# A change to a kernel

A Trainium2 kernel in Tile for eight cores. Each change is traced through the code before it is run; then its result is given, and at the end why.

## The inputs

From the reference program:

~~~python
kernel_name = 'mk_flamingo_gated_d1_seqx_r4_2bcc33'
~~~

The reference program's inputs, by name, type and shape, before any split over the cores:

~~~text
x: bfloat16 [8, 256, 512]
ctx_2048: bfloat16 [8, 256, 512]
mask_Bx1x2048_fk1: bfloat16 [8, 1, 512]
g_xattn: bfloat16 [1]
g_ffn: bfloat16 [1]
L0_xattn_Wq: bfloat16 [256, 256]
L0_xattn_bq: bfloat16 [256]
L0_xattn_Wk: bfloat16 [256, 256]
L0_xattn_bk: bfloat16 [256]
L0_xattn_Wv: bfloat16 [256, 256]
L0_xattn_bv: bfloat16 [256]
L0_ffn_Wr: bfloat16 [32, 512]
L0_ffn_U: bfloat16 [32, 512, 16]
L0_ffn_V: bfloat16 [32, 16, 512]
L0_ffn_attr: bfloat16 [32, 32]
L0_ffn_Wa: bfloat16 [1, 32]
~~~

## The kernel

This version passes the check below.

~~~python
from concourse import bass, mybir
from concourse.libnrt import PhysicalAddress
from concourse.masks import make_identity
from concourse.replica_groups import get_dma_mask_from_physical
import concourse.tile as tile
F32 = mybir.dt.float32
BF16 = mybir.dt.bfloat16
ALU = mybir.AluOpType
ACTF = mybir.ActivationFunctionType
ET = mybir.EngineType
AX = mybir.AxisListType
R8 = ("core_a", "core_b", "hbm")
T = 512
EPS = 1e-5
def input_shard_spec():
    return {
        "x": (R8, None, None),
        "ctx_2048": (R8, None, None),
        "mask_Bx1x2048_fk1": (R8, None, None),
    }
def logical_to_phys(logical, node):
    for k in range(128):
        pa = PhysicalAddress.from_phys(k, node_id=node)
        if pa.to_logical() == logical:
            return pa
    raise AssertionError(logical)
def kernel(tc: tile.TileContext, ins: dict, outs: list) -> None:
    nc = tc.nc
    x_d, c_d, m_d = ins["x"], ins["ctx_2048"], ins["mask_Bx1x2048_fk1"]
    out = outs[0]
    V, G, S, P = nc.vector, nc.gpsimd, nc.scalar, nc.tensor
    FG = [(0, 128), (128, 64), (192, 64)]
    with (
        tc.sbuf_pool(name="const", bufs=1) as cp,
        tc.sbuf_pool(name="work", bufs=2) as wp,
        tc.sbuf_pool(name="epool", bufs=6) as ep,
        tc.psum_pool(name="ps_s", bufs=3) as ps_s,
        tc.psum_pool(name="ps_acc", bufs=1) as ps_acc,
        tc.psum_pool(name="ps_w", bufs=1) as ps_w,
    ):
        x_sb = cp.tile([128, 2, T], BF16, name="x_sb")
        ctx_sb = cp.tile([128, 2, T], BF16, name="ctx_sb")
        w_sb = cp.tile([128, 3, 2, 256], BF16, name="w_sb")
        nc.sync.dma_start(out=x_sb[:, 0], in_=x_d[0, 0:128, :])
        S.dma_start(out=x_sb[:, 1], in_=x_d[0, 128:256, :])
        nc.sync.dma_start(out=w_sb[:, 0], in_=ins["L0_xattn_Wk"].rearrange("(a p) c -> p a c", p=128))
        S.dma_start(out=w_sb[:, 1], in_=ins["L0_xattn_Wq"].rearrange("(a p) c -> p a c", p=128))
        nc.sync.dma_start(out=ctx_sb[:], in_=c_d[0].rearrange("(a p) t -> p a t", p=128))
        S.preload_act_table_set("natural_log_exp_and_others")
        nc.sync.dma_start(out=w_sb[:, 2], in_=ins["L0_xattn_Wv"].rearrange("(a p) c -> p a c", p=128))
        ident = cp.tile([128, 128], BF16, name="ident")
        ones = cp.tile([128, 128], BF16, name="ones")
        bpad = cp.tile([1, 2, 16, 32], BF16, name="bpad")
        wT = cp.tile([128, 2, 2, 16, 32], BF16, name="wT")
        V.memset(bpad[:], 0.0)
        V.memset(ones[:], 1.0)
        V.memset(bpad[:, 0, :, 16:17], 1.0)
        V.memset(bpad[:, 1, :, 17:18], 999424.0)
        V.memset(wT[:], 0.0)
        eps_t = cp.tile([128, 1], F32, name="eps_t")
        V.memset(eps_t[:], EPS)
        ones_t = cp.tile([128, 128], BF16, name="ones_t")
        V.memset(ones_t[:], 1.0 / T)
        mhalf = cp.tile([128, 1], F32, name="mhalf")
        V.memset(mhalf[:], -0.5)
        bvb = cp.tile([128, 256], BF16, name="bvb")
        msk = cp.tile([128, 4], BF16, name="msk")
        gg = cp.tile([128, 2], BF16, name="gg")
        for bi, nm in enumerate(("L0_xattn_bk", "L0_xattn_bq")):
            G.dma_start(out=bpad[:, bi, :, 0:16], in_=ins[nm].rearrange("(o h d) -> o h d", o=1, d=16))
        G.affine_select(ident[:], ones[:], [[-1, 128]], ALU.is_equal, 0.0, base=0, channel_multiplier=1)
        G.dma_start(out=msk[:], in_=m_d[0, 0].rearrange("(p c) -> p c", c=4))
        G.dma_start(out=bvb[:], in_=ins["L0_xattn_bv"].rearrange("(o c) -> o c", o=1).broadcast_to([128, 256]))
        G.dma_start(out=gg[:, 0:1], in_=ins["g_xattn"].rearrange("(o c) -> o c", o=1).broadcast_to([128, 1]))
        G.dma_start(out=gg[:, 1:2], in_=ins["g_ffn"].rearrange("(o c) -> o c", o=1).broadcast_to([128, 1]))
        wr_sb = cp.tile([32, T], BF16, name="wr_sb")
        nc.sync.dma_start(out=wr_sb[:], in_=ins["L0_ffn_Wr"][:, :])
        attr_sb = cp.tile([32, 32], BF16, name="attr_sb")
        nc.sync.dma_start(out=attr_sb[:], in_=ins["L0_ffn_attr"][:, :])
        wa_sb = cp.tile([32, 1], BF16, name="wa_sb")
        nc.sync.dma_start(out=wa_sb[:], in_=ins["L0_ffn_Wa"].rearrange("o a -> a o"))
        xg = []
        for g, (lo, n) in enumerate(FG[0:2]):
            xt = cp.tile([n, T], BF16, name=f"xg{g}")
            nc.sync.dma_start(out=xt[:], in_=x_d[0, lo : lo + n, :])
            xg.append(xt)
        u_sb = cp.tile([128, 32, 64], BF16, name="u_sb")
        nc.sync.dma_start(out=u_sb[:], in_=ins["L0_ffn_U"].rearrange("s (p c) r -> p s (c r)", c=4))
        v_sb = cp.tile([128, 4, T], BF16, name="v_sb")
        for qq in range(4):
            nc.sync.dma_start(
                out=v_sb[32 * qq : 32 * qq + 32],
                in_=ins["L0_ffn_V"].rearrange("s (m q) h -> q s m h", q=4)[qq],
            )
        st = cp.tile([128, 2, V.BN_STATS_DIM], F32, name="st")
        mv = cp.tile([128, 2, 2], F32, name="mv")
        xn = cp.tile([128, 2, T], BF16, name="xn")
        rstd = cp.tile([128, 2], F32, name="rstd")
        wvT = cp.tile([128, 2, 256], BF16, name="wvT")
        bias = cp.tile([128, 8], F32, name="bias")
        kT = cp.tile([128, 4, T], BF16, name="kT")
        qT = cp.tile([128, 4, T], BF16, name="qT")
        vaug = cp.tile([128, 4, 16, 17], BF16, name="vaug")
        def w_half(wi, o, pool, tag, eng):
            pt = pool.tile([128, 2, 128], BF16, name="pt", tag=tag)
            for a in range(2):
                P.transpose(pt[:, a], w_sb[:, wi, o, a * 128 : (a + 1) * 128], ident[:])
            eng(wT[:, wi, :, 8 * o : 8 * o + 8, 0:16], pt[:].rearrange("p a (h d) -> p a h d", d=16))
        def project(i, which, pool, tag, act=False):
            src = ctx_sb if which == 0 else xn
            dst = kT if which == 0 else qT
            pp = pool.tile([128, T], F32, name="pp", tag=tag)
            for a in range(2):
                P.matmul(
                    pp[:],
                    wT[:, which, a].rearrange("p h d -> p (h d)")[:, i * 128 : (i + 1) * 128],
                    src[:, a],
                    start=a == 0,
                    stop=a == 1,
                )
            kq[i, which] = pp
            if act is not None:
                evac_kq(i, which, act)
        kq = {}
        def evac_kq(i, which, act):
            pp = kq.pop((i, which))
            dst = kT if which == 0 else qT
            o = dst[:, i].rearrange("k (c p) -> k c p", c=4)
            r = pp[:].rearrange("k (p c) -> k c p", c=4)
            b = bias[:, 4 * which + i : 4 * which + i + 1]
            if act == "split":
                S.activation(o[:, 0:2], r[:, 0:2], ACTF.Identity, bias=b)
                V.tensor_scalar(o[:, 2:4], r[:, 2:4], b, None, ALU.add)
            elif act:
                S.activation(o, r, ACTF.Identity, bias=b)
            else:
                V.tensor_scalar(o, r, b, None, ALU.add)
        def v_weights(pool, tag):
            pt = pool.tile([128, 2, 256], BF16, name="ptv", tag=tag)
            for a in range(2):
                for o in range(2):
                    P.transpose(pt[:, a, o * 128 : (o + 1) * 128], w_sb[:, 2, o, a * 128 : (a + 1) * 128], ident[:])
            V.tensor_copy(wvT[:], pt[:])
        bvm = cp.tile([128, 4, 256], BF16, name="bvm")
        def project_v():
            pp = ps_s.tile([128, 4, 256], F32, name="ppv", tag="sp")
            for c in range(4):
                for a in range(2):
                    P.matmul(
                        pp[:, c],
                        ctx_sb[:, a].rearrange("k (p c) -> k c p", c=4)[:, c],
                        wvT[:, a],
                        start=a == 0,
                        stop=a == 1,
                    )
            return pp
        def evac_v(pp):
            for c in range(4):
                V.scalar_tensor_tensor(
                    vaug[:, c, :, 0:16],
                    pp[:, c].rearrange("p (h d) -> p h d", d=16),
                    msk[:, c : c + 1],
                    bvm[:, c].rearrange("p (h d) -> p h d", d=16),
                    ALU.mult,
                    ALU.add,
                )
        tg = cp.tile([128, 2], F32, name="tg")
        tmg = cp.tile([128, 4], F32, name="tmg")
        def gates():
            V.tensor_scalar(tg[:], tg[:], 1.0, None, ALU.add)
            V.reciprocal(tg[:], tg[:])
            V.tensor_scalar(tg[:], tg[:], -2.0, 1.0, ALU.mult, ALU.add)
            V.tensor_scalar(tmg[:], msk[:], tg[:, 0:1], None, ALU.mult)
        xc = cp.tile([128, 2, T], BF16, name="xc")
        xcT = cp.tile([128, 4, 256], BF16, name="xcT")
        wrT = cp.tile([128, 4, 32], BF16, name="wrT")
        aw = cp.tile([128, 32], F32, name="aw")
        def prep_x():
            pt = ps_w.tile([128, 2, 4, 128], BF16, name="ptx", tag="w")
            for a in range(2):
                for c in range(4):
                    P.transpose(pt[:, a, c], xc[:, a].rearrange("k (p c) -> k c p", c=4)[:, c], ident[:])
            for a in range(2):
                V.tensor_copy(xcT[:, :, a * 128 : (a + 1) * 128], pt[:, a])
        def prep_router():
            pt = ps_w.tile([128, 5, 32], BF16, name="ptr", tag="w")
            for c in range(4):
                P.transpose(pt[:, c], wr_sb[:].rearrange("k (p c) -> k c p", c=4)[:, c], ident[0:32, 0:32])
            P.transpose(pt[0:32, 4], attr_sb[:], ident[0:32, 0:32])
            V.tensor_copy(wrT[:], pt[:, 0:4])
            atT = cp.tile([32, 32], BF16, name="atT")
            V.tensor_copy(atT[:], pt[0:32, 4])
            war = cp.tile([32, 128], BF16, name="war")
            V.tensor_copy(war[:], wa_sb[:].broadcast_to([32, 128]))
            pz = ps_w.tile([128, 32], F32, name="pz", tag="w")
            P.matmul(pz[:], war[:], atT[:], start=True, stop=True)
            awl = cp.tile([128, 32], F32, name="awl")
            V.tensor_copy(awl[:], pz[:])
            S.activation(aw[:], awl[:], ACTF.Exp, scale=-1.0)
        def router_gate():
            V.tensor_scalar(aw[:], aw[:], 1.0, None, ALU.add)
            V.reciprocal(aw[:], aw[:])
        uc = cp.tile([128, 4, T], BF16, name="uc")
        def prep_u(c):
            V.tensor_copy(
                uc[:, c].rearrange("p (r s) -> p r s", r=16),
                u_sb[:, :, c * 16 : (c + 1) * 16].rearrange("p s r -> p r s"),
            )
        at_t = [cp.tile([128, 4, n], BF16, name=f"at{g}") for g, (lo, n) in enumerate(FG)]
        x2_t = [cp.tile([128, 4, n], BF16, name=f"x2_{g}") for g, (lo, n) in enumerate(FG)]
        xz_t = [cp.tile([128, 4, n], BF16, name=f"xz{g}") for g, (lo, n) in enumerate(FG)]
        sq_t = [cp.tile([128, 4, n], BF16, name=f"sq{g}") for g, (lo, n) in enumerate(FG)]
        GRP = [(0, 0), (0, 64), (1, 0), (2, 0)]
        lands = [cp.tile([n, 8, T], BF16, name=f"land{g}") for g, (lo, n) in enumerate(FG)]
        with tc.collective(
            replica_groups=[list(range(8))], shared_outs=[l[:] for l in lands], sems=3
        ) as cc:
            es = {}
            accs = {}
            def burst(n, hold=False):
                i, c = divmod(n, 4)
                held = None
                for pair in range(2):
                    sp = ps_s.tile([128, 2, T], F32, name="sp", tag="sp")
                    for jj in range(2):
                        j = pair * 2 + jj
                        P.matmul(
                            sp[:, jj],
                            kT[32 * j : 32 * j + 32, i, c * 128 : (c + 1) * 128],
                            qT[32 * j : 32 * j + 32, i, :],
                            start=True,
                            stop=True,
                        )
                    e = ep.tile([128, 2, T], BF16, name="e")
                    es[n, pair] = e
                    def act(e=e, sp=sp):
                        S.activation(e[:], sp[:], ACTF.Exp, scale=0.25)
                    if hold and pair == 1:
                        held = act
                    else:
                        act()
                return held
            def pv(n, pair):
                i, c = divmod(n, 4)
                first = c == 0 and pair == 0
                if first:
                    accs[i] = ps_acc.tile([128, T], F32, name="acc", tag="acc")
                av = accs[i][:, 0:272].rearrange("p (c h e) -> p c h e", c=4, h=4)
                e = es.pop((n, pair))
                for jj in range(2):
                    j = pair * 2 + jj
                    for tcn in range(4):
                        P.matmul(
                            av[:, tcn, j],
                            e[:, jj, tcn * 128 : (tcn + 1) * 128],
                            vaug[:, c, 4 * i + j],
                            start=first and jj == 0 and tcn == 0,
                            stop=pair == 1 and c == 3 and jj == 1 and tcn == 3,
                            skip_group_check=True,
                        )
            def normalise(i, last):
                g, off = GRP[i]
                av = accs[i][:, 0:272].rearrange("p (c h e) -> p c h e", c=4, h=4)
                at, x2 = (t[:, :, off : off + 64] for t in (at_t[g], x2_t[g]))
                r = wp.tile([128, 4, 4], F32, name="r")
                V.tensor_scalar(r[:], av[:, :, :, 16], 1e-36, None, ALU.max)
                V.reciprocal(r[:], r[:])
                V.tensor_tensor(r[:], r[:], tmg[:].unsqueeze(2).broadcast_to([128, 4, 4]), ALU.mult)
                V.tensor_tensor(
                    at.rearrange("p c (h d) -> p c h d", d=16),
                    av[:, :, :, 0:16],
                    r[:].unsqueeze(3).broadcast_to([128, 4, 4, 16]),
                    ALU.mult,
                )
                E = V if last else G
                E.tensor_tensor(x2, at, xcT[:, :, 64 * i : 64 * i + 64], ALU.add)
            def ffn(g):
                lo, n = FG[g]
                last = g == 2
                at, x2, xz, sq = at_t[g], x2_t[g], xz_t[g], sq_t[g]
                def bank(shape, nm):
                    if last:
                        return ps_s.tile(shape, F32, name=nm, tag="sp")
                    return ps_w.tile(shape, F32, name=nm, tag="w")
                def attn_back(dst, start):
                    for c in range(4):
                        P.matmul(
                            dst.rearrange("k (p c) -> k c p", c=4)[:, c], at[:, c], ident[:], start=start and c == 0,
                            stop=not start and c == 3, skip_group_check=True,
                        )
                if last:
                    stt = bank([128, T], "stt")[:]
                    hub = bank([128, T], "hub")[:]
                else:
                    stt = hub = bank([128, T], "stt")[:]
                mean, sc, ss = stt[:, 0:n], stt[0:n, 128:160], stt[0:n, 160:161]
                if n == 64:
                    hu = hub[:, 192:448].rearrange("k (m t) -> k m t", m=4)
                for c in range(4):
                    P.matmul(mean, ones_t[:], at[:, c], start=c == 0, stop=c == 3)
                V.tensor_tensor(xz[:], x2[:], mean.unsqueeze(1).broadcast_to([128, 4, n]), ALU.subtract)
                V.tensor_tensor(sq[:], xz[:], xz[:], ALU.mult)
                if not last:
                    yield
                for c in range(4):
                    P.matmul(sc, xz[:, c], wrT[:, c], start=c == 0, stop=c == 3)
                for c in range(4):
                    P.matmul(ss, sq[:, c], ones_t[:, 0:1], start=c == 0, stop=c == 3)
                if n == 128:
                    scs = wp.tile([n, 33], F32, name=f"scs{g}")
                    V.tensor_copy(scs[:], stt[0:n, 128:161])
                    sc, ss = scs[:, 0:32], scs[:, 32:33]
                def hidden(hu, ms=range(4)):
                    for m in ms:
                        for c in range(4):
                            P.matmul(
                                hu[:, m],
                                uc[:, c, m * 128 : (m + 1) * 128],
                                xz[:, c],
                                start=c == 0,
                                stop=c == 3,
                            )
                if last:
                    hidden(hu)
                rs = wp.tile([n, 1], F32, name=f"rs{g}")
                if last:
                    S.activation(rs[:], ss, ACTF.Ln, bias=eps_t[0:n])
                    S.activation(rs[:], rs[:], ACTF.Exp, scale=-0.5)
                else:
                    var = wp.tile([n, 1], F32, name=f"var{g}")
                    V.tensor_scalar(var[:], ss, EPS, None, ALU.add)
                    G.tensor_tensor(rs[:], var[:], mhalf[0:n], ALU.pow)
                m8 = wp.tile([n, 8], F32, name=f"m8{g}")
                V.max(m8[:], sc)
                d = wp.tile([n, 32], F32, name=f"d{g}")
                V.tensor_scalar(d[:], sc, m8[:, 0:1], None, ALU.subtract)
                p = wp.tile([n, 32], F32, name=f"p{g}")
                z = wp.tile([n, 1], F32, name=f"z{g}")
                S.activation(p[:], d[:], ACTF.Exp, scale=rs[:], accum_out=z[:])
                hus = wp.tile([128, 4, n], BF16, name=f"hus{g}")
                if not last:
                    yield
                    if n == 128:
                        hu = bank([128, 4, n], "hu")[:]
                        hidden(hu, range(2))
                        yield
                        hidden(hu, range(2, 4))
                    else:
                        hidden(hu)
                V.tensor_copy(hus[:], hu)
                if last:
                    gx = hub[:, 448 : 448 + n]
                    xa = ps_acc.tile([n, T], F32, name="xa", tag="acc")[:]
                    P.matmul(xa, ident[:, 64:128], x_sb[:, 1], start=True, stop=False, skip_group_check=True)
                    attn_back(xa, False)
                    xs = wp.tile([n, T], F32, name=f"xs{g}")
                    S.copy(xs[:], xa)
                elif n == 64:
                    yield
                mp = wp.tile([n, 4, 32], BF16, name=f"mp{g}")
                s2 = wp.tile([n, 1], F32, name=f"s2{g}")
                ga = wp.tile([n, 1], F32, name=f"ga{g}")
                junk = wp.tile([n, 32], F32, name=f"junk{g}")
                hg = wp.tile([128, 4, n], BF16, name=f"hg{g}")
                V.scalar_tensor_tensor(
                    mp[:],
                    sc.unsqueeze(1).broadcast_to([n, 4, 32]),
                    m8[:, 1:2],
                    p[:].unsqueeze(1).broadcast_to([n, 4, 32]),
                    ALU.is_ge,
                    ALU.mult,
                    accum_out=s2[:],
                )
                def expand(src):
                    P.matmul(gx, src[:].rearrange("k q s -> k (q s)"), ident[0:n, 0:n], start=True, stop=True)
                    V.tensor_tensor(hg[:], gx.unsqueeze(1).broadcast_to([128, 4, n]), hus[:], ALU.mult)
                if last:
                    expand(mp)
                V.scalar_tensor_tensor(junk[:], mp[:, 0], 4.0, aw[0:n], ALU.mult, ALU.mult, accum_out=ga[:])
                rr = wp.tile([n, 1], F32, name=f"rr{g}")
                co = wp.tile([n, 1], F32, name=f"co{g}")
                rt = wp.tile([n, 1], F32, name=f"rt{g}")
                V.scalar_tensor_tensor(rr[:], z[:], 4e-8, s2[:], ALU.mult, ALU.add)
                V.tensor_tensor(rt[:], rs[:], tg[0:n, 1:2], ALU.mult)
                V.reciprocal(rr[:], rr[:])
                V.tensor_tensor(rt[:], rt[:], rr[:], ALU.mult)
                V.scalar_tensor_tensor(co[:], ga[:], 0.8, rr[:], ALU.mult, ALU.mult)
                V.scalar_tensor_tensor(co[:], co[:], 3.6, rt[:], ALU.add, ALU.mult)
                if not last:
                    mpc = wp.tile([n, 4, 32], BF16, name=f"mpc{g}")
                    V.tensor_scalar(mpc[:], mp[:], co[:], None, ALU.mult)
                    yield
                    gx = bank([128, n], "gx")[:]
                    expand(mpc)
                    yield
                y = bank([n, T], "y")
                yo = wp.tile([n, T], BF16, name=f"yo{g}")
                if not last:
                    attn_back(y[:], True)
                for m in range(4):
                    P.matmul(y[:], hg[:, m], v_sb[:, m], start=last and m == 0, stop=m == 3, skip_group_check=True)
                if last:
                    V.scalar_tensor_tensor(yo[:], y[:], co[:], xs[:], ALU.mult, ALU.add)
                else:
                    V.tensor_tensor(yo[:], y[:], xg[g][:], ALU.add)
                send(g, yo)
            def send(g, yo):
                lo, n = FG[g]
                sem = cc.sems[g]
                for arm in tc.SwitchCoreId([ET.Pool, ET.SP], n=128):
                    base = arm.logical - arm.logical % 8
                    rank = arm.logical % 8
                    pas = [logical_to_phys(base + r, arm.node_id_4) for r in range(8)]
                    masks = [get_dma_mask_from_physical(pa.phys, pas[0].phys) for pa in pas]
                    if rank:
                        cc.remote_dma(
                            lands[g][:, rank],
                            yo[:],
                            remote_sem=sem,
                            pid=pas[0].pnc,
                            routing_id=pas[0].rid,
                            dma_engine_mask=masks[rank],
                        )
                    else:
                        if g == 0:
                            cc.wait_entry_barrier(synchronizes=[l[:] for l in lands])
                        nc.sync.dma_start(out=out[0, lo : lo + n, :], in_=yo[:])
                        cc.wait_inc(sem, sum(bin(m).count("1") for m in masks[1:]), acquire=[lands[g][:]])
                        nc.sync.dma_start(
                            out=out[1:8, lo : lo + n, :].rearrange("b t h -> t b h"), in_=lands[g][:, 1:8]
                        )
            with tc.manual_schedule(engines={ET.PE, ET.DVE, ET.Activation}):
                warm = ps_w.tile([128, T], F32, name="warm", tag="w")
                def warm_up(k):
                    for _ in range(k):
                        P.matmul(warm[:, 0:128], ones[:], ones[:], start=True, stop=True)
                warm_up(26)
                V.bn_stats(st[:, 0], x_sb[:, 0])
                V.bn_stats(st[:, 1], x_sb[:, 1])
                for a in range(2):
                    V.bn_aggr(mv[:, a], st[:, a : a + 1])
                S.activation(rstd[:], mv[:, :, 1], ACTF.Ln, bias=eps_t[:])
                S.activation(rstd[:], rstd[:], ACTF.Exp, scale=-0.5)
                w_half(0, 0, ps_s, "sp", V.tensor_copy)
                w_half(1, 0, ps_s, "sp", S.copy)
                warm_up(4)
                for a in range(2):
                    V.tensor_scalar(xn[:, a], x_sb[:, a], mv[:, a, 0:1], rstd[:, a : a + 1], ALU.subtract, ALU.mult)
                project(0, 0, ps_s, "sp", act=None)
                warm_up(2)
                bps = ps_acc.tile([128, 8], F32, name="bps", tag="acc")
                for n in range(8):
                    P.matmul(
                        bps[:, n : n + 1],
                        bpad[:, n // 4].rearrange("o h d -> o (h d)")[:, (n % 4) * 128 : (n % 4 + 1) * 128],
                        ones[0:1, 0:1],
                        start=True,
                        stop=True,
                    )
                S.copy(bias[:], bps[:])
                evac_kq(0, 0, False)
                project(0, 1, ps_s, "sp", act=True)
                v_weights(ps_w, "w")
                for c in range(4):
                    G.tensor_copy(vaug[:, c, :, 16], msk[:, c : c + 1].broadcast_to([128, 16]))
                    V.tensor_scalar(bvm[:, c], bvb[:], msk[:, c : c + 1], None, ALU.mult)
                burst(0)
                ppv = project_v()
                w_half(0, 1, ps_w, "w", V.tensor_copy)
                w_half(1, 1, ps_acc, "acc", V.tensor_copy)
                evac_v(ppv)
                for a in range(2):
                    V.tensor_scalar(xc[:, a], x_sb[:, a], mv[:, a, 0:1], None, ALU.subtract)
                def dummy(k):
                    wd = ps_w.tile([128, T], F32, name="wd", tag="w")
                    for _ in range(k):
                        P.matmul(wd[:], ident[:], x_sb[:, 0], start=True, stop=True)
                gens = {}
                def step(g):
                    def run():
                        if g not in gens:
                            gens[g] = ffn(g)
                        next(gens[g], None)
                    return run
                def proj(i, w):
                    return lambda: project(i, w, ps_w, "w")
                def u(c):
                    return lambda: prep_u(c)
                def gate_exp():
                    S.activation(tg[:], gg[:], ACTF.Exp, scale=2.0)
                fill = {
                    0: [proj(1, 0), gate_exp],
                    1: [proj(1, 1)],
                    2: [prep_x, gates],
                    3: [lambda: dummy(1), prep_router, u(0), u(1)],
                    4: [proj(2, 0)],
                    5: [proj(2, 1), u(2)],
                    6: [proj(3, 0), router_gate, u(3)],
                    7: [proj(3, 1)],
                    8: [lambda: dummy(2)],
                    9: [step(0), lambda: dummy(1)],
                    10: [step(0)],
                    11: [step(0)],
                    13: [step(1)],
                    14: [step(1)],
                    15: [step(1)],
                }
                late = {8: [step(0)], 9: [step(0)], 10: [step(0)], 12: [step(1)], 13: [step(1)], 14: [step(1)]}
                for n in range(16):
                    held = burst(n + 1, hold=n in (9, 13)) if n < 15 else None
                    edge = n > 0 and n % 4 == 0
                    if edge:
                        pv(n - 1, 1)
                        normalise(n // 4 - 1, False)
                    for f in fill.get(n, []):
                        f()
                    if held:
                        held()
                    if n > 1 and n % 4 == 1:
                        pv(n - 1, 0)
                    if n > 0 and not edge:
                        pv(n - 1, 1)
                    if not edge:
                        pv(n, 0)
                    for f in late.get(n, []):
                        f()
                pv(15, 1)
                normalise(3, True)
                step(2)()
~~~

## The check

Each version is built for the chip and then run in the instruction-level simulator with its race detector on. The run must end, and the outputs must be finite and agree with the reference within bounds. A version can fail by a data race, a semaphore race, a deadlock, NaN or inf, wrong values, a read of memory that it has not written, or a refusal by the build. The simulator fills memory that was never written with NaN and refuses most reads of bytes that still belong to an earlier tile. Tile gives a tile its slot at its first write; tiles of one tag take their slots in the order in which the code first writes them, while other ready work may be reordered; a deadlock over slots is found when the kernel is built.

## Change 1, to the kernel above

~~~diff
--- before.py
+++ after.py
@@ -80,7 +80,7 @@
         wa_sb = cp.tile([32, 1], BF16, name="wa_sb")
         nc.sync.dma_start(out=wa_sb[:], in_=ins["L0_ffn_Wa"].rearrange("o a -> a o"))
         xg = []
-        for g, (lo, n) in enumerate(FG[0:2]):
+        for g, (lo, n) in enumerate(FG[0:1]):
             xt = cp.tile([n, T], BF16, name=f"xg{g}")
             nc.sync.dma_start(out=xt[:], in_=x_d[0, lo : lo + n, :])
             xg.append(xt)
@@ -217,11 +217,14 @@
         ) as cc:
             es = {}
             accs = {}
-            def burst(n, hold=False):
+            def burst(n, hold=False, pre=0):
                 i, c = divmod(n, 4)
                 held = None
                 for pair in range(2):
                     sp = ps_s.tile([128, 2, T], F32, name="sp", tag="sp")
+                    if pair == 0:
+                        for _ in range(pre):
+                            P.matmul(sp[:, 0], ident[:], x_sb[:, 0], start=True, stop=True)
                     for jj in range(2):
                         j = pair * 2 + jj
                         P.matmul(
@@ -272,7 +275,7 @@
                     r[:].unsqueeze(3).broadcast_to([128, 4, 4, 16]),
                     ALU.mult,
                 )
-                E = V if last else G
+                E = V if i >= 2 else G
                 E.tensor_tensor(x2, at, xcT[:, :, 64 * i : 64 * i + 64], ALU.add)
             def ffn(g):
                 lo, n = FG[g]
@@ -334,19 +337,18 @@
                 V.max(m8[:], sc)
                 d = wp.tile([n, 32], F32, name=f"d{g}")
                 V.tensor_scalar(d[:], sc, m8[:, 0:1], None, ALU.subtract)
+                if not last:
+                    yield
                 p = wp.tile([n, 32], F32, name=f"p{g}")
                 z = wp.tile([n, 1], F32, name=f"z{g}")
                 S.activation(p[:], d[:], ACTF.Exp, scale=rs[:], accum_out=z[:])
                 hus = wp.tile([128, 4, n], BF16, name=f"hus{g}")
+                if g == 1:
+                    yield
                 if not last:
-                    yield
                     if n == 128:
                         hu = bank([128, 4, n], "hu")[:]
-                        hidden(hu, range(2))
-                        yield
-                        hidden(hu, range(2, 4))
-                    else:
-                        hidden(hu)
+                    hidden(hu)
                 V.tensor_copy(hus[:], hu)
                 if last:
                     gx = hub[:, 448 : 448 + n]
@@ -355,7 +357,7 @@
                     attn_back(xa, False)
                     xs = wp.tile([n, T], F32, name=f"xs{g}")
                     S.copy(xs[:], xa)
-                elif n == 64:
+                elif g == 0:
                     yield
                 mp = wp.tile([n, 4, 32], BF16, name=f"mp{g}")
                 s2 = wp.tile([n, 1], F32, name=f"s2{g}")
@@ -395,12 +397,18 @@
                     yield
                 y = bank([n, T], "y")
                 yo = wp.tile([n, T], BF16, name=f"yo{g}")
-                if not last:
+                if g == 1:
+                    P.matmul(y[:], ident[:, 0:64], x_sb[:, 1], start=True, stop=False, skip_group_check=True)
+                    attn_back(y[:], False)
+                    yield
+                elif g == 0:
                     attn_back(y[:], True)
                 for m in range(4):
                     P.matmul(y[:], hg[:, m], v_sb[:, m], start=last and m == 0, stop=m == 3, skip_group_check=True)
                 if last:
                     V.scalar_tensor_tensor(yo[:], y[:], co[:], xs[:], ALU.mult, ALU.add)
+                elif g == 1:
+                    S.copy(yo[:], y[:])
                 else:
                     V.tensor_tensor(yo[:], y[:], xg[g][:], ALU.add)
                 send(g, yo)
@@ -497,17 +505,18 @@
                     5: [proj(2, 1), u(2)],
                     6: [proj(3, 0), router_gate, u(3)],
                     7: [proj(3, 1)],
-                    8: [lambda: dummy(2)],
-                    9: [step(0), lambda: dummy(1)],
                     10: [step(0)],
                     11: [step(0)],
+                    12: [step(0)],
                     13: [step(1)],
                     14: [step(1)],
-                    15: [step(1)],
+                    15: [lambda: dummy(2)],
                 }
-                late = {8: [step(0)], 9: [step(0)], 10: [step(0)], 12: [step(1)], 13: [step(1)], 14: [step(1)]}
+                late = {8: [step(0)], 9: [step(0)], 11: [step(0)], 13: [step(1)], 15: [step(1), step(1)]}
                 for n in range(16):
-                    held = burst(n + 1, hold=n in (9, 13)) if n < 15 else None
+                    if n == 14:
+                        step(1)()
+                    held = burst(n + 1, hold=n == 10, pre={7: 1, 8: 2, 9: 2, 10: 1}.get(n, 0)) if n < 15 else None
                     edge = n > 0 and n % 4 == 0
                     if edge:
                         pv(n - 1, 1)
@@ -525,5 +534,6 @@
                     for f in late.get(n, []):
                         f()
                 pv(15, 1)
+                step(1)()
                 normalise(3, True)
                 step(2)()
~~~

### Trace

1. Hunks in order.
 - H1: `FG[0:1]` leaves only `xg[0]`; the `xg1` tile and its load go.
 - H2: `burst` gains `pre`, dummy matmuls into `sp[:, 0]` (tag `sp`, 3 slots of two banks).
 - H3: `E = V if i >= 2 else G`, the engine of the `x2` add for i = 2.
 - H4: in `ffn`, a yield moves before `p`; g = 1 gets another before `hidden`; g = 0's `hidden` is no longer split.
 - H5: the yield after `hus` is now for g = 0, not n = 64.
 - H6: for g = 1, `y` (tag `w`, 1 slot) starts with an identity matmul of `x_sb[:, 1]`, then `attn_back(y[:], False)`, then a yield; `S.copy(yo[:], y[:])` evacuates.
 - H7: `fill`, `late`, `hold`, `pre` and direct `step(1)()` calls change.

2. H1: who still reads `xg[1]`? The sole read is `V.tensor_tensor(yo[:], y[:], xg[g][:], ALU.add)`, in the else branch. g = 2 takes `if last`, g = 1 takes `elif g == 1`, so only g = 0 arrives there, and `xg[0]` is loaded. SBUF shrinks by 1 KiB per partition.

3. H4, H5, H7: do the calls match the generator segments for g = 0?
 - The segments end at: yield after `sq`; yield after `d`; yield after `hus` (`elif g == 0`); yield after `mpc`; yield after `expand(mpc)`; the end with `send`. That is six.
 - The calls are late 8, late 9, fill 10, fill 11, late 11, fill 12. That is six, so `send(0)` is emitted in fill 12.
 - Inputs: `normalise(1, False)` runs at the edge n = 8, before late 8, so both halves of `at_t[0]` and `x2_t[0]` have writers first.

4. The same for g = 1.
 - Segments: after `sq`; after `d`; after creating `hus` (`if g == 1: yield`); after `mpc`; after `expand`; after `attn_back`; the end. That is seven.
 - Calls: fill 13, late 13, the call before burst at n = 14, fill 14, late 15 twice, and the one after `pv(15, 1)`. That is seven, so `send(1)` is emitted.
 - `normalise(2, False)` runs at n = 12, before fill 13. Group 2 still runs in one `step(2)()` with no yield reached, because every yield excludes `last`.

5. Can the single `w` slot form a cycle under the fixed orders of PE, DVE and Activation?
 - g = 0: `stt` is last read by `V.tensor_copy(scs[:], stt[0:n, 128:161])` in segment 2, after `xz` read `mean`. `hu` is first written in segment 3 and last read by the `hus` copy there. `gx` in segment 5 ends at `hg`; `y` comes in segment 6. No other `w` tile lies between, since the dummies at 8 and 9 are gone and `proj(3, 1)` is evacuated at n = 7.
 - g = 1: `stt` also holds `hu` in columns 192:448; its last reader is `mp`, which reads `sc`, in segment 4 at fill 14. `dummy(2)` in fill 15 writes `wd` after that. Then `gx` and `y` come in late 15.
 - Could `dummy(2)` sit before a last reader of `stt`? Segment 4 is wholly in fill 14, so every release precedes `wd` in program order. After segment 6 no `w` tile is created before segment 7. No cycle.

6. Does `hidden` in g = 1 harm `sc`, kept in the same bank? The Trainium skill (PSUM page) says `first_mm` clears the bank's bits and not its data. `sc` and `ss` are complete and never accumulated again, so `mp` later reads intact values. Same-bank access by DVE and PE inside one tile is serialised by Tile's bank tracking.

7. `hold` at n = 10: `burst(11)` withholds the Exp of pair 1 until after fill 10.
 - Fill 10 is g = 0's segment 3: the `p` Exp, `hidden`, and the `hus` copy. Its inputs are `rs`, `d`, `xz` and `uc`, none from the held Exp.
 - `held()` precedes `pv(9, 1)` and `pv(10, 0)`, and pair (11, 1) is consumed at n = 12. Live `e` tiles at n = 10 are (9,1), (10,0), (10,1), (11,0), (11,1): five of six slots.
 - At n = 9 the count is six, from (8,0) to (10,1), which just fits and has no hold now.

8. The call before `burst(15)` puts the g = 1 `p` Exp ahead of burst 15's Exps on Activation. It waits on `d` (DVE, late 13) and `rs` (`G ... ALU.pow`, late 13). Could Pool be stuck behind `send(0)`? That block is emitted in fill 12. On rank 0 its `cc.wait_inc` needs other ranks' group 0 sends, which rest only on their own earlier work; the entry barrier is met once. Pool work needed by group 0 was emitted earlier. No cycle across cores appears in the printed lines.

9. H3: `xcT`, `at` and `x2` are bf16 SBUF tiles starting at partition 0, legal for the Vector engine. The move also puts `x2` for i = 2 in DVE order before the `xz` that reads it. Both inputs start in one quadrant, so the two-input hang condition is absent.

10. H2: `sp[:, 0]` is [128, 512] fp32, one bank; `ident[:]` by `x_sb[:, 0]` gives exactly that shape. Does the dummy corrupt the scores? The first real matmul into `sp[:, 0]` has `start=True` over all 128 partitions and 512 columns, so it overwrites. Activation reads only afterwards.
 - A PE collision? The dummy uses all 128 rows; the following one for j = 0 uses rows 0:32, a part of the same rows. The skill's measured collision concerns different row tiles of one tiling mode; j = 0 and j = 1 go to separate banks. For full-array followed by a 32-row tile the Trainium skill does not say more than that matmuls start and complete in program order. A small residual risk stays.
 - Indices: `pre` at n = 7 to 10 affects bursts 8 to 11 only.

11. H6, values. `FG[1]` is rows 128 to 191; `x_sb[:, 1]` holds rows 128 to 255, and `ident[:, 0:64]` selects partitions 0 to 63: rows 128 to 191. The output is [64, 512], one bank. This replaces `xg[1]` in the sum exactly once, as `S.copy` adds nothing.

12. H6, flags. The identity matmul has `start=True` over the whole bank. `attn_back(y[:], False)` passes `start=False` for each c and covers columns c::4, adding the attention. At c = 3 it sets `stop=True`. Do the four `v_sb` matmuls with `start=False` still accumulate?
 - The skill's PSUM page says `last_mm` has no observable effect and bits stay set until the next `first_mm` on that bank and quadrant. Between segments 6 and 7 only `pv(15, 1)` runs on PE, in `ps_acc`'s bank. So they add.
 - All these matmuls carry `skip_group_check=True`, so the early stop is not put to the group check.
 - `hg` already carries `co` through `mpc`, so no scale is missing after the copy.

13. `S.copy(yo[:], y[:])` reads PSUM fp32 and writes bf16 in SBUF, legal for ScalarE. It is emitted before `send(1, yo)`. Writers of `yo` per group are single, and the `yo{g}` tags differ.

14. Weighing: step counts are six and seven as needed, no slot order closes a cycle, and the residual is added once. The riskiest new access is the accumulation into `y` after a `stop=True`; it is closed by the bits staying set and by `skip_group_check=True`. The dummy in `sp[:, 0]` is closed by `start=True` of the score matmul, with the mixed tile sizes as the remaining doubt. The forecast is a pass.

Verdict before the run: it passes the check (chance of passing: 87 in 100).

### Result

The version passed the check.

## Why change 1 passed

A near version deadlocked:

~~~text
concourse.bass_interp.DeadlockException: Deadlock detected!
Tile wd_629 (needed by I-630, InstMatmult from kernel.py::482) is waiting for a slot of tag 'w' of pool 'ps_w' (bufs=1); all of that tag's slots are held by stt_612.
If the tiles on a line above must be live at the same time, raise bufs= for their tag or give some of them another tag.
Core 0, ins I-632, InstMatmult from kernel.py::253 deadlocked waiting for instruction I-630, InstMatmult from kernel.py::482 to start in instruction I-632
Core 0, ins I-633, InstMatmult from kernel.py::253 deadlocked waiting for instruction I-632, InstMatmult from kernel.py::253 to start in instruction I-633
[cut]
~~~

From that version to this one:

~~~diff
--- before.py
+++ after.py
@@ -218,9 +218,12 @@
             es = {}
             accs = {}
-            def burst(n, hold=False):
+            def burst(n, hold=False, pre=0):
                 i, c = divmod(n, 4)
                 held = None
                 for pair in range(2):
                     sp = ps_s.tile([128, 2, T], F32, name="sp", tag="sp")
+                    if pair == 0:
+                        for _ in range(pre):
+                            P.matmul(sp[:, 0], ident[:], x_sb[:, 0], start=True, stop=True)
                     for jj in range(2):
                         j = pair * 2 + jj
@@ -503,6 +506,4 @@
                     6: [proj(3, 0), router_gate, u(3)],
                     7: [proj(3, 1)],
-                    8: [lambda: dummy(2)],
-                    9: [lambda: dummy(1)],
                     10: [step(0)],
                     11: [step(0)],
@@ -516,5 +517,5 @@
                     if n == 14:
                         step(1)()
-                    held = burst(n + 1, hold=n == 10) if n < 15 else None
+                    held = burst(n + 1, hold=n == 10, pre={7: 1, 8: 2, 9: 2, 10: 1}.get(n, 0)) if n < 15 else None
                     edge = n > 0 and n % 4 == 0
                     if edge:
~~~

The easiest place to break was tag `w` of `ps_w`, which has one slot, between the first two segments of `ffn(0)`. `late` at 8 runs segment 1: it writes `stt` and yields after `sq`. `late` at 9 runs segment 2, whose `sc` and `ss` matmuls still write `stt` and whose `V.tensor_copy(scs[:], stt[0:n, 128:161])` reads it last.

The near version kept `9: [lambda: dummy(1)]`, and `fill` runs before `late` in one trip. Its `wd` matmul therefore stood on PE ahead of the matmuls that finish with `stt`. The message shows the wait that follows: `wd_629`, needed by I-630, waits for a slot of `w` held by `stt_612`, and the matmuls I-632 and I-633 wait behind I-630.

This version drops the dummies at 8 and 9. It issues the PE filler in `burst` instead, as `P.matmul(sp[:, 0], ident[:], x_sb[:, 0], start=True, stop=True)`, inside a tag-`sp` tile that the burst needs anyway. The score matmul's own `start=True` overwrites it.

The kernel before the change also had `dummy(1)` at 9, but `step(0)` stood before it and finished segment 2 first. The remaining `dummy(2)` at 15 follows fill 14, where `stt` of g = 1 has its last reader, `mp`. The deciding rule, one slot per `bufs=1` tag under a fixed PE order, comes from the code and the message.

The trace in hindsight. The forecast was right. Step 5 decided it: it walked the `w` tiles in order, noted that "the dummies at 8 and 9 are gone", and placed `dummy(2)` after the last reader of `stt`.

The recounts agree: six segments and calls for g = 0, seven for g = 1, five live `e` tiles at n = 10 and six at n = 9. Step 14 names the accumulation into `y` as riskiest, while the near version shows the `w` slot to be the tighter place.

Step 8 leaned on unprinted barrier behaviour. It also reasoned as if `cc.wait_inc` might hold Pool; here that call only declares a count and holds no engine, so it could not block Pool. The pass settles step 10's mixed-tile doubt for the checker only; on a chip it was not run.

To carry over. When generator segments are moved to other trips under a manual schedule, check that no other tile of a one-slot tag is first written between a tile's first write and its last use. Put filler matmuls in a tile that is due to be overwritten anyway.
